# A change to a kernel

A Trainium2 kernel in raw Bass. Each change is traced through the code before it is run; then its result is given, and at the end why.

## The inputs

From the reference program:

~~~python
kernel_name = 'mk_conv_preact_d4_conv_nchw128_4a3cc7'
~~~

The reference program's inputs, by name, type and shape:

~~~text
x: float32 [8, 128, 64, 64]
L0_conv_conv_w: float32 [64, 64, 3, 3]
L0_conv_conv_b: float32 [64]
L0_conv_expand_w: float32 [64, 128]
L0_conv_concat_w: float32 [128, 64]
L0_conv_concat_b: float32 [64]
L0_conv_ln_g: float32 [64]
L0_conv_ln_b: float32 [64]
L0_conv_in_w: float32 [64, 256]
L0_conv_in_b: float32 [256]
L0_conv_conv1d_w: float32 [3, 128]
L0_conv_conv1d_b: float32 [128]
L0_conv_xproj_w: float32 [128, 36]
L0_conv_dt_w: float32 [4, 128]
L0_conv_dt_b: float32 [128]
L0_conv_A_log: float32 [128, 16]
L0_conv_D_ssm: float32 [128]
L0_conv_out_w: float32 [128, 64]
L0_conv_out_b: float32 [64]
L1_conv_w_down: float32 [128, 128, 9]
L1_conv_w_up: float32 [128, 128, 9]
L1_conv_w_right: float32 [128, 128, 9]
L1_conv_w_left: float32 [128, 128, 9]
L2_conv_w1: float32 [128, 128, 5, 1]
L2_conv_w3: float32 [128, 1, 3, 1]
L2_conv_w4: float32 [128, 3, 1, 8]
L3_conv_offset_w: float32 [27, 128, 3, 3]
L3_conv_offset_b: float32 [27]
L3_conv_dcn_w: float32 [128, 128, 3, 3]
L3_conv_dcn_b: float32 [128]
L3_conv_gamma: float32 [128]
L3_conv_beta: float32 [128]
~~~

## The kernel

This version passes the check below. Parts that the changes do not touch are left out, as marked.

~~~python
from contextlib import ExitStack
import concourse.bass as bass
import numpy as np
from concourse import mybir
F32 = mybir.dt.float32
F32R = mybir.dt.float32r
U32 = mybir.dt.uint32
ALU = mybir.AluOpType
ACT = mybir.ActivationFunctionType
AX_X = mybir.AxisListType.X
P = 128
B, H, W = 8, 64, 64
HW = H * W
CH = 512
NCH = HW // CH
ROWS = CH // W
HALF = 64
NS = 16
PADH, PADW = 3, 2
HP, WP = H + 2 * PADH, W + 2 * PADW
TAPS = 9
# ... lines 22 to 24 left out
def after(eng, sem, k, lag=0):
# ... lines 26 to 28 left out
def host_constants():
# ... lines 30 to 32 left out
    mean64[:HALF, :] = 1.0 / HALF
    centre = np.zeros((P, P), np.float32)
    for half in (0, HALF):
        centre[:HALF, half:half + HALF] = np.eye(HALF) - 1.0 / HALF
    pick = np.zeros((P, 32), np.float32)
    for k in range(64):
        pick[k, k % 32] = 1.0
    small = np.concatenate([ident, group_mean, mean64, centre, pick], axis=1)
    p = np.arange(P)
    base = np.zeros((P, 2, NCH, TAPS, 4), np.float32)
    for t in range(HW // P):
        for k in range(TAPS):
            base[:, 0, t // 4, k, t % 4] = 2 * t + p // W + k // 3
            base[:, 1, t // 4, k, t % 4] = p % W + k % 3
    return small, base.reshape(P, -1)
def group_norm_scales(nc, ctx_outer, G, summed=False):
    with ExitStack() as ctx:
        tag = G.tag
        mv = ctx.enter_context(nc.sbuf_tensor(f"gn_mv{tag}", [P, B, 2], F32))
        moments = ctx.enter_context(nc.sbuf_tensor(f"gn_moments{tag}", [P, 2, B], F32))
        mean = ctx.enter_context(nc.sbuf_tensor(f"gn_mean{tag}", [P, 2, B], F32))
        var = ctx.enter_context(nc.sbuf_tensor(f"gn_var{tag}", [P, B], F32))
        ps = ctx.enter_context(nc.psum_tensor(f"gn_ps{tag}", [P, 2, B], F32))
        (s_step, s_ps, s_std), done = G.gn_sems, G.gn_done
        S = done * (B + 8)
        G.gn_done += 1
        with nc.Block() as block:
            @block.vector
            def _(dve):
                if summed:
                    for half in (4, 2, 1):
                        if half < 4:
                            dve.wait_ge(s_step, S + 3 - half)
                        x = G.sums[:].rearrange("p b a c -> p (b a) c")
                        nc.vector.tensor_tensor(x[:, :, 0:half], x[:, :, 0:half], x[:, :, half:2 * half], ALU.add).then_inc(s_step, 1)
                    dve.wait_ge(s_step, S + 3)
                    nc.vector.tensor_scalar(moments[:].rearrange("p a b -> p b a"), G.sums[:, :, :, 0], 1.0 / HW, None,
                                            ALU.mult).then_inc(s_step, B)
                else:
                    for b in range(B):
                        nc.vector.bn_aggr(mv[:, b, :], G.stats[:, b, :, :].rearrange("p c s -> p (c s)")).then_inc(s_step, 1)
                    dve.wait_ge(s_step, S + B)
                    nc.vector.tensor_copy(moments[:, 0, :], mv[:, :, 0]).then_inc(s_step, 1)
                    nc.vector.tensor_tensor(var[:], mv[:, :, 0], mv[:, :, 0], ALU.mult).then_inc(s_step, 1)
                    dve.wait_ge(s_step, S + B + 2)
                    nc.vector.tensor_tensor(moments[:, 1, :], mv[:, :, 1], var[:], ALU.add).then_inc(s_step, 1)
                dve.wait_ge(s_ps, done + 1)
                nc.vector.tensor_copy(mean[:], ps[:]).then_inc(s_step, 1)
                dve.wait_ge(s_step, S + B + 4)
                nc.vector.tensor_tensor(var[:], mean[:, 0, :], mean[:, 0, :], ALU.mult).then_inc(s_step, 1)
                dve.wait_ge(s_step, S + B + 5)
                nc.vector.tensor_tensor(mean[:, 1, :], mean[:, 1, :], var[:], ALU.subtract).then_inc(s_step, 1)
                dve.wait_ge(s_std, done + 1)
                nc.vector.reciprocal(G.rstd[:], mv[:, :, 0]).then_inc(s_step, 1)
                dve.wait_ge(s_step, S + B + 7)
                nc.vector.scalar_tensor_tensor(G.shift[:], mean[:, 0, :], -1.0, G.rstd[:], ALU.mult, ALU.mult).then_inc(s_step, 1)
                dve.wait_ge(s_step, S + B + 8)
            @block.tensor
            def _(pe):
                pe.wait_ge(s_step, S + B + 3)
                nc.tensor.matmul(ps[:].rearrange("p a b -> p (a b)"), G.group_mean, moments[:].rearrange("p a b -> p (a b)"),
                                 start=True, stop=True).then_inc(s_ps, 1)
            @block.scalar
            def _(act):
                act.wait_ge(s_step, S + B + 6)
                nc.scalar.activation(mv[:, :, 0], mean[:, 1, :], ACT.Sqrt, bias=G.eps5[:, 0:1]).then_inc(s_std, 1)
def layer1(nc, G, outer, x1_dram):
    NG, NI, LINES = 2, G.NI, H - 1
    HALFWAY = H // 2
    MID = TAPS // 2
    INSIDE = [(k, max(0, MID - k), W - max(0, k - MID)) for k in (MID, *range(MID), *range(MID + 1, TAPS))]
    with ExitStack() as ctx:
        def sb(name, shape, dt=F32):
            return ctx.enter_context(nc.sbuf_tensor(name, shape, dt))
        def sem(name):
            return ctx.enter_context(nc.semaphore(name))
        weights2 = Layer2Weights(nc, G, outer, ctx)
        raw = sb("prop_raw", [P, TAPS * P])
        w_hi = sb("prop_w_hi", [P, 2, TAPS * P], F32R)
        w_lo = sb("prop_w_lo", [P, 2, TAPS * P], F32R)
# ... lines 113 to 127 stand in the diff
        s_added = sem("p_first_x1_added")
        XV = G.X[:].rearrange("p b (h w) -> p b h w", h=H)
        first_x1 = G.ring[:, 0:HW // (4 * P), :].rearrange("p r e -> p (r e)").rearrange("p (h w) -> p h w", h=H)
        names = ["w_down", "w_up", "w_right", "w_left"]
        def line(d, s, t):
            idx = t if d % 2 == 0 else t * -1 + (H - 1)
            if d < 2:
                return XV[:, NI * s:NI * s + NI, idx, :]
            return XV[:, NI * s:NI * s + NI, :, idx]
        with nc.Block() as block:
            @block.sync
            def _(sp):
                sp.dma_start(raw[:], G.d[names[0]]).then_inc(s_raw, 16)
                for b in range(NI, B):
                    sp.dma_start(G.X[:, b, 0:HALFWAY * W], x1_dram[:, b * HW:b * HW + HALFWAY * W]).then_inc(G.x_landed[b], 16)
                for b in range(G.KEEP, B):
                    sp.dma_start(G.X[:, b, HALFWAY * W:HW], x1_dram[:, b * HW + HALFWAY * W:(b + 1) * HW]).then_inc(s_late, 16)
                weights2.load(sp)
                sp.dma_start(first_x1[:].rearrange("p h w -> p (h w)"), x1_dram[:, 0:HW]).then_inc(G.first_x1_landed, 16)
                for d in range(1, 4):
                    sp.wait_ge(s_wlo, d)
                    sp.dma_start(raw[:], G.d[names[d]]).then_inc(s_raw, 16)
            @block.gpsimd
            def _(pool):
                for d in range(4):
                    pool.wait_ge(s_whi, d + 1)
                    pool.tensor_tensor(w_lo[:, d % 2, :], raw[:], w_hi[:, d % 2, :].bitcast(F32), ALU.subtract).then_inc(s_wlo, 1)
                clear = G.ring[0:W + 1, HW // (4 * P):, :]
                pool.memset(clear.rearrange("p r e -> p (r e)"), 0.0).then_inc(s_zero, 1)
                weights2.make(pool)
                pool.wait_ge(s_zero, 1)
                flat_clear = clear.rearrange("p r e -> p (r e)")
                second = G.table[1, 0:(W + 1) * (W + 1), :].rearrange("(y x) e -> y (x e)", x=W + 1)
                for e0 in range(0, second.shape[1], flat_clear.shape[1]):
                    n = min(flat_clear.shape[1], second.shape[1] - e0)
                    pool.dma_start(second[:, e0:e0 + n], flat_clear[:, 0:n]).then_inc(G.table_cleared, 16)
            @block.scalar
            def _(act):
                def split(d):
                    if d >= 2:
                        for s in range(NG):
                            act.wait_ge(s_conv[s], LINES * (d - 1))
                    act.wait_ge(s_raw, 16 * (d + 1))
# ... lines 171 to 179 stand in the diff
                        act.activation(x, x, ACT.Identity, bias=G.shift[:, b:b + 1],
                                       scale=G.rstd[:, b:b + 1]).then_inc(s_norm[s], 1)
                def first_sweep():
                    for s in range(NG):
                        for b in range(NI * s, NI * s + NI):
                            act.wait_ge(G.x_landed[b], 32)
                        normalise(s, 0, 2)
                        act.wait_ge(s_norm[s], NI)
                        round_line(0, 0, s)
                        if s == 0:
                            split(0)
                    for first, last in ((1, HALFWAY - 1), (HALFWAY - 1, LINES)):
                        if first > 1:
                            act.wait_ge(s_late, 16 * (B - G.KEEP))
                            split(1)
# ... lines 195 to 203 stand in the diff
                        act.wait_ge(s_new[s], LINES * d)
                        act.wait_ge(s_lo[s], H * d)
# ... lines 206 to 214 stand in the diff
                    pe.wait_ge(s_wlo, d + 1)
# ... lines 216 to 230 stand in the diff
                def rest_of_line(d, t, s):
                    dve.wait_ge(s_hi[s], t + (1 + H * d))
                    dve.tensor_tensor(lo[s], line(d, s, t), hi[s].bitcast(F32),
                                      ALU.subtract).then_inc(s_lo[s], 1)
                def add_first_x1(t):
                    dve.wait_ge(s_lo[0], t + (1 + H * 3))
                    x = line(3, 0, t)[:, 0, :]
                    dve.tensor_tensor(x, x, first_x1[:, :, t * -1 + (H - 1)], ALU.add).then_inc(s_added, 1)
                for d in range(4):
                    for s in range(NG):
                        rest_of_line(d, 0, s)
                    if d == 3:
# ... lines 243 to 254 stand in the diff
                            dve.wait_ge(s_new[s], t + LINES * d)
                            rest_of_line(d, t, s)
                            if s == 0 and d == 3:
                                add_first_x1(t - 1)
                for s in range(NG):
                    dve.wait_ge(s_lo[s], 4 * H)
                add_first_x1(H - 1)
                dve.wait_ge(s_added, H)
class Layer2Weights:
    def __init__(self, nc, G, outer, ctx):
        def sb(where, name, shape):
            return where.enter_context(nc.sbuf_tensor(name, shape, F32))
        self.G = G
        G.w7, G.edge, G.w4 = sb(outer, "l2_w7", [P, K7, P]), sb(outer, "l2_edge", [P, 4, P]), sb(outer, "l2_w4", [P, GT, P])
        self.w1, self.w3 = sb(ctx, "l2_w1", [P, K1, P]), sb(ctx, "l2_w3", [P, K3, P])
        self.w4g, self.tmp = sb(ctx, "l2_w4g", [P, GT, 8]), sb(ctx, "l2_tmp", [P, P])
        self.landed = ctx.enter_context(nc.semaphore("c_weights_landed"))
        self.made = ctx.enter_context(nc.semaphore("c_weights_made"))
    def load(self, sp):
        d = self.G.d
        sp.dma_start(self.w1[:], d["l2_w1"]).then_inc(self.landed, 16)
        sp.dma_start(self.w3[:].rearrange("p a o -> p (a o)"), d["l2_w3"].to_broadcast([P, K3 * P])).then_inc(self.landed, 16)
        sp.dma_start(self.w4g[:], d["l2_w4"]).then_inc(self.landed, 16)
    def make(self, pool):
        w7, edge, w4, w1, w3, tmp = self.G.w7, self.G.edge, self.G.w4, self.w1, self.w3, self.tmp
        pool.wait_ge(self.landed, 48)
        n = 0
        def done(ins):
            nonlocal n
            n += 1
            ins.then_inc(self.made, 1)
            pool.wait_ge(self.made, n)
        for j in range(K7):
            first = True
            for a in range(K3):
                if 0 <= j - a < K1:
                    dst = w7[:, j, :] if first else tmp[:]
                    done(pool.tensor_tensor(dst, w1[:, j - a, :], w3[:, a, :], ALU.mult))
                    if not first:
                        done(pool.tensor_tensor(w7[:, j, :], w7[:, j, :], tmp[:], ALU.add))
                    first = False
        for e, (a, b1) in enumerate([(0, 3), (0, 4), (2, 0), (2, 1)]):
            done(pool.tensor_tensor(tmp[:], w1[:, b1, :], w3[:, a, :], ALU.mult))
            done(pool.tensor_scalar(edge[:, e, :], tmp[:], -1.0, None, ALU.mult))
        for k in range(GT):
            done(pool.tensor_copy(w4[:, k, :].rearrange("p (r g) -> p r g", g=8),
                                  self.w4g[:, k:k + 1, :].to_broadcast([P, P // 8, 8])))
def load_images_and_weights(nc, G, T, x_dram, clear):
    with ExitStack() as ctx:
        def sb(name, shape, dt=F32):
            return ctx.enter_context(nc.sbuf_tensor(name, shape, dt))
        expand = sb("w_expand", [P, HALF])
        concat = sb("w_concat", [P, HALF])
        folded = sb("w_folded", [P, P])
        in_raw = sb("w_in_raw", [P, 2 * P])
        cols = sb("w_cols", [P, 16])
        xproj = sb("w_xproj", [P, 36])
        inw = sb("w_inw", [P, P])
        c1row = sb("w_c1row", [P, 3 * P])
        xdt = sb("w_xdt", [4, P])
        dtw = sb("w_dtw", [4, P])
        ps = ctx.enter_context(nc.psum_tensor("w_ps", [P, 8, P], F32))
        s_zero, s_ld, s_mm, s_v, s_hw, s_st = [ctx.enter_context(nc.semaphore(f"w0_{n}"))
                                               for n in ("zero", "landed", "products", "made", "halves_landed", "stats")]
        s_exp = ctx.enter_context(nc.semaphore("w0_exponential"))
        concat_b, ln_g, ln_b, out_b, d_ssm = (cols[:, k:k + 1] for k in range(5))
        c1w = cols[:, 5:8]
        with nc.Block() as block:
            @block.gpsimd
            def _(pool):
                for t in (T.pairs, T.low, T.direct, folded, in_raw, cols, T.bc, T.out, T.fin_b, T.dt_b):
                    flat = t[:] if len(t.shape) == 2 else t[:].rearrange("p a b -> p (a b)")
                    pool.memset(flat, 0.0).then_inc(s_zero, 1)
                pool.memset(T.one[:], 1.0).then_inc(s_zero, 1)
                pool.memset(T.minus[:], -1.0).then_inc(s_zero, 1)
                pool.memset(T.zero[:], 0.0).then_inc(s_zero, 1)
                for flat in clear:
                    pool.memset(flat, 0.0).then_inc(s_zero, 1)
                pool.wait_ge(s_zero, 13 + len(clear))
            @block.sync
            def _(sp):
                sp.dma_start(G.small[:], G.d["small"]).then_inc(s_ld, 16)
                for b in range(4):
                    sp.dma_start(G.X[:, b, :], x_dram[b]).then_inc(G.x_landed[b], 16)
# ... lines 339 to 358 left out
            def _(pe):
                pe.wait_ge(s_ld, 1000)
                pe.matmul(ps[0:HALF, 0, 0:HALF], concat[:], expand[:], start=True, stop=True).then_inc(s_mm, 1)
                pe.matmul(ps[0:HALF, 4, 0:HALF], expand[:], concat[:], start=True, stop=True).then_inc(s_mm, 1)
                pe.wait_ge(s_v, 2)
                pe.matmul(ps[:, 0, :], folded[:], G.centre, start=True, stop=True).then_inc(s_mm, 1)
                pe.matmul(ps[:, 4, 0:1], G.centre, concat_b, start=True, stop=True).then_inc(s_mm, 1)
                pe.wait_ge(s_v, 4)
                pe.matmul(ps[:, 0, :], xdt[:], dtw[:], start=True, stop=True).then_inc(s_mm, 1)
                for h in range(2):
                    pe.matmul(ps[:, 4, h:h + 1], in_raw[:, h * P:(h + 1) * P], ln_b, start=True, stop=True).then_inc(s_mm, 1)
# ... lines 370 to 374 left out
            def _(dve):
# ... lines 376 to 384 left out
                dve.tensor_copy(folded[0:HALF, 0:HALF], ps[0:HALF, 0, 0:HALF]).then_inc(s_v, 1)
                dve.tensor_copy(T.direct[0:HALF, 0:HALF], ps[0:HALF, 4, 0:HALF]).then_inc(s_v, 1)
                dve.wait_ge(s_mm, 4)
                dve.tensor_copy(T.centred[:], ps[:, 0, :]).then_inc(s_v, 1)
                dve.tensor_copy(T.centred_b[:], ps[:, 4, 0:1]).then_inc(s_v, 1)
                dve.wait_ge(s_mm, 7)
                dve.tensor_copy(T.dt[:], ps[:, 0, :]).then_inc(s_v, 1)
                dve.tensor_tensor(T.in_b[:], T.in_b[:], ps[:, 4, 0:2], ALU.add).then_inc(s_v, 1)
# ... lines 393 to 395 left out
                dve.scalar_tensor_tensor(T.scan_b[:, 0:1], c1w[:, 2:3], T.in_b[:, 0:1], T.conv1d_b[:], ALU.mult, ALU.add).then_inc(s_v, 1)
                dve.wait_ge(s_v, 9)
                dve.scalar_tensor_tensor(T.scan_b[:, 1:2], c1w[:, 1:2], T.in_b[:, 0:1], T.scan_b[:, 0:1], ALU.mult, ALU.add).then_inc(s_v, 1)
                dve.wait_ge(s_v, 10)
                dve.scalar_tensor_tensor(T.scan_b[:, 2:3], c1w[:, 0:1], T.in_b[:, 0:1], T.scan_b[:, 1:2], ALU.mult, ALU.add).then_inc(s_v, 1)
# ... lines 401 to 407 left out
                dve.tensor_tensor(T.fin_b[0:HALF, :], T.fin_b[0:HALF, :], out_b[0:HALF, :], ALU.add).then_inc(s_v, 1)
# ... lines 409 to 421 left out
def layer0(nc, G, x_dram, x1_dram, c_dram):
# ... lines 423 to 427 left out
    with ExitStack() as ctx:
        def sb(name, shape, dt=F32):
            return ctx.enter_context(nc.sbuf_tensor(name, shape, dt))
# ... lines 431 to 443 left out
        T.zero = sb("m_zero", [P, W + 2])
        xa = sb("m_xa", [P, 2, CH])
        xb = sb("m_xb", [P, 2, ROWS + 2, W])
        xn = sb("m_xn", [P, 2, ROWS + 2, W + 2])
# ... lines 448 to 468 left out
        pf = [ctx.enter_context(nc.psum_tensor(f"m_pf{i}", [P, CH], F32)) for i in range(2)]
        pB = ctx.enter_context(nc.psum_tensor("m_pB", [P, NB, CH], F32))
        pY = ctx.enter_context(nc.psum_tensor("m_pY", [P, CH], F32))
        pO = ctx.enter_context(nc.psum_tensor("m_pO", [P, CH], F32))
# ... lines 473 to 476 left out
        def sem(name):
            q = ctx.enter_context(nc.semaphore("m_" + name))
            credited.append(q)
            return q
# ... lines 481 to 484 left out
        s.dterm, s.y, s.out, s.fin, s.add = (sem(n) for n in ("dterm", "y", "out", "fin", "add"))
        s.B, s.dA, s.U, s.S, s.HC, s.sum = (sem(n) for n in ("B", "dA", "U", "S", "HC", "sum"))
# ... lines 487 to 490 left out
        s.C = [ctx.enter_context(nc.semaphore(f"m_C_landed{q}")) for q in range(4)]
        s.xa = [ctx.enter_context(nc.semaphore(f"m_xa_landed{i}")) for i in range(2)]
        s.xbl = [ctx.enter_context(nc.semaphore(f"m_xb_landed{i}")) for i in range(2)]
        s.res = [ctx.enter_context(nc.semaphore(f"m_res_landed{i}")) for i in range(2)]
        s.stored = ctx.enter_context(nc.semaphore("m_stored"))
        s.passed = ctx.enter_context(nc.semaphore("m_waits_passed"))
# ... lines 497 to 506 left out
        def front_pe(g, b, c, what):
# ... lines 508 to 516 left out
            if what in ("tap 0", "tap 1", "tap 2"):
# ... lines 518 to 523 left out
                mm = pe.matmul(pf[0][:], T.scan_in[rows, j, :], un[rows, par, j:j + CH], start=(j == 0), stop=(j == 2))
                if j == 2:
                    mm.then_inc(s.cv, 1)
# ... lines 527 to 537 left out
        def front_act(g, b, c, what):
            act, par = nc.scalar, c % 2
            if what == "norm":
# ... lines 541 to 543 left out
                def tokens(part, first, last):
                    return act.activation(xnc[part, c % 4, first:last], xa[part, par, first:last], ACT.Identity,
                                          bias=G.shift[part, bass.ds(b, 1)], scale=G.rstd[part, bass.ds(b, 1)])
                if c == NCH - 1:
                    act.activation(xnc[HALF:P, c % 4, CH - W:CH], T.zero[HALF:P, 0:W], ACT.Copy)
                    tokens(slice(0, HALF), CH - W, CH)
                    tokens(slice(0, P), 0, CH - W).then_inc(s.norm, 1)
                else:
                    tokens(slice(0, P), 0, CH).then_inc(s.norm, 1)
            if what == "halo":
                after(act, s.u, g, 1)
                after(act, s.cv, g, 2)
                act.activation(un[:, par, 0:2], T.zero[:, 0:2] if c == 0 else un[:, 1 - par, CH:CH + 2],
                               ACT.Copy).then_inc(s.halo, 1)
            if what == "pad":
# ... lines 559 to 561 left out
                def rows(part, first, last):
                    return act.activation(xn[part, par, first:last, 1:1 + W], xb[part, par, first:last, :], ACT.Identity,
                                          bias=T.shift_hw[part, bass.ds(b, 1)], scale=T.scale_hw[part, bass.ds(b, 1)])
                if c == 0:
                    act.activation(xn[HALF:P, par, 0, :], T.zero[HALF:P, :], ACT.Copy)
                    rows(slice(0, HALF), 0, ROWS)
                    rows(slice(HALF, P), 1, ROWS + 2).then_inc(s.xn, 1)
                elif c == NCH - 1:
                    act.activation(xn[HALF:P, par, ROWS + 1, :], T.zero[HALF:P, :], ACT.Copy)
# ... lines 571 to 604 left out
            if what == "round B, C":
                after(act, s.bc, g)
                after(act, s.B, 16 * g - 16, 1)
                act.activation(bcs[:, par, :], pf[0][:], ACT.Copy)
                act.wait_ge(s.c_stored, 16 * g + (16 + CREDIT - 32))
                after(act, s.blo, g, 2)
                act.activation(bcf[0:HALF + NS, par, :], pf[0][0:HALF + NS, :], ACT.Copy).then_inc(s.c_out, 1)
# ... lines 612 to 618 left out
        def front_pool(g, b, c, what):
# ... lines 620 to 632 left out
            if what == "softplus":
# ... lines 634 to 637 left out
                pool.tensor_tensor(rest[:], rest[:], ln[:], ALU.add).then_inc(s.r3, 1)
            if what == "dt":
                after(pool, s.r3, g)
                after(pool, s.xb, g)
                pool.tensor_tensor(dt[:, par, :], dt[:, par, :], rest[:], ALU.add).then_inc(s.dt, 1)
# ... lines 643 to 647 left out
        def program(eng, at, chunk, front, finish, before=lambda: None):
            def parts(n, one_ahead, two_ahead):
# ... lines 650 to 653 left out
            def image(b, last):
# ... lines 655 to 658 left out
                for c in range(NCH):
                    prev = place(c - 1) if c else (b * NCH - 1, b - 1, NCH - 1) if last else None
                    chunk(b * NCH + c, b, c, prev, lambda n: parts(n, place(c + 1), place(c + 2)))
            for n in range(NS):
                parts(n, None, (0, 0, 0))
            for n in range(NS):
                parts(n, (0, 0, 0), (1, 0, 1))
            before()
            image(0, False)
            with eng.Fori(1, B) as b:
                image(b, True)
            finish(B * NCH - 1, B - 1, NCH - 1)
        with nc.Block() as block:
            @block.sync
            def _(sp):
                def x_centre(g, b, c):
# ... lines 675 to 678 left out
                    n = CH - W * (c == NCH - 1)
                    sp.dma_start(xa[HALF:P, c % 2, 0:n], x_dram[bass.ds(b, 1), HALF:P, c * CH + W:c * CH + W + n]
                                 .rearrange("o p f -> p (o f)")).then_inc(s.xa[c % 2], 16)
                def x_hw(g, b, c):
# ... lines 683 to 686 left out
                    sp.dma_start(xb[HALF:P, c % 2, top:ROWS + 2 - bottom, :].rearrange("p h w -> p (h w)"),
                                 x_dram[bass.ds(b, 1), HALF:P, first * W:last * W]
# ... lines 689 to 695 left out
                def store(g, c):
                    after(sp, s.add, g)
# ... lines 698 to 745 left out
                with sp.Fori(1 + KEEP, B - 1) as b:
# ... lines 747 to 751 left out
                for b in range(KEEP, G.NI):
# ... lines 753 to 759 left out
            def _(pe):
                def sum_state(g, n):
# ... lines 762 to 764 left out
                    pe.matmul(pY[:], G.ident, hc[:, n % NHC, :], start=False, stop=(n == NS - 1),
                              skip_group_check=True).then_inc(s.sum, 1)
# ... lines 767 to 775 left out
                def taps(g, c):
                    out = pO[:].rearrange("p (h w) -> p h w", w=W)
# ... lines 778 to 780 left out
                    for k in range(2):
                        yield pe.matmul(out, T.low[HALF:P, k, :], xn[HALF:P, c % 2, 2:2 + ROWS, 2 * k:2 * k + W],
                                        start=False, stop=False)
                    for k in range(3):
                        yield pe.matmul(out, T.pairs[:, k, :], xn[:, c % 2, 0:ROWS, k:k + W], start=False, stop=False)
# ... lines 786 to 808 left out
            def _(act):
                after(act, s.border, 0)
                def direct_term(g, c):
                    after(act, s.y, g, 1)
                    act.activation(pY[:], xc[:, c % 2, :], ACT.Copy, scale=T.D[:, 0:1]).then_inc(s.dterm, 1)
# ... lines 814 to 823 left out
                def statistics(g, b, c):
                    after(act, s.add, g)
                    apart(act, s.passed)
                    x = res[:, c % 2, :]
                    act.activation(fin[:], x, ACT.Copy, accum_out=G.sums[:, bass.ds(b, 1), 0, c:c + 1].rearrange("p o c -> p (o c)")).then_inc(s.squares, 1)
                    after(act, s.squares, 2 * g)
                    apart(act, s.passed)
                    act.activation(fin[:], x, ACT.Square,
                                   accum_out=G.sums[:, bass.ds(b, 1), 1, c:c + 1].rearrange("p o c -> p (o c)")).then_inc(s.squares, 1)
# ... lines 833 to 850 left out
            def _(pool):
# ... lines 852 to 858 left out
                def result(g, b, c):
                    pool.wait_ge(s.res[c % 2], 8 * g + (16 - 8 * (c % 2)))
                    after(pool, s.fin, g)
                    pool.tensor_tensor(res[:, c % 2, :], res[:, c % 2, :], fin[:], ALU.add).then_inc(s.add, 1)
# ... lines 863 to 870 left out
            def _(dve):
# ... lines 872 to 875 left out
                def chunk(g, b, c, prev, parts_ahead):
# ... lines 877 to 883 left out
                    for n in range(NS):
# ... lines 885 to 891 left out
                        dve.tensor_tensor_scan(h[:, n, :], dA[:, n % NDA, :], pB[:, n % NB, :],
                                               T.zero[:, 0:1] if c == 0 else h[:, n, CH - 1:CH],
                                               ALU.mult, ALU.add).then_inc(s.S, 1)
# ... lines 895 to 899 left out
def layers2_and_3(nc, G, x1_dram, x3_dram, out):
    E = W + 1
    NT = CH // P
    NG = TAPS * NT
# ... lines 904 to 910 left out
    QUAD, QUADS = 32, P // 32
# ... lines 912 to 949 left out
    with ExitStack() as ctx:
        def sb(name, shape, dt=F32):
            return ctx.enter_context(nc.sbuf_tensor(name, shape, dt))
        def sem(name):
            return ctx.enter_context(nc.semaphore(name))
        table = G.table
        base = sb("d_base", [P, 2, NCH, NG])
# ... lines 957 to 962 left out
        with ExitStack() as ctx2:
            def sb2(name, shape, dt=F32):
                return ctx2.enter_context(nc.sbuf_tensor(name, shape, dt))
            def bank(name, shape):
                return ctx2.enter_context(nc.psum_tensor(name, shape, F32))
# ... lines 968 to 979 left out
            mask = sb2("d_mask", [P, NG])
            V, F, T1 = (sb2(f"d_{n}", [P, 2, NG]) for n in ("V", "F", "T1"))
            I = sb2("d_I", [P, 2, NG], mybir.dt.int32)
            WT = sb2("d_WT", [P, 2, 2, NG])
            J = sb2("d_J", [P, NG])
            tb = sb2("d_table_base", [P, 1])
            IDX = sb2("d_idx", [P, NCH, NG], U32)
            W4 = sb2("d_w4", [P, NCH, NG * 4])
            idx_now = sb2("d_idx_now", [P, 2, NG], U32)
            w_now = sb2("d_w_now", [P, 2, NG * 4])
# ... lines 990 to 1013 left out
            s_xn, s_conv, s_mask = sem("d_xn_ready"), sem("d_offsets_summed"), sem("d_mask")
            credited = (s_offs, s_omT, s_tabT, s_tT, s_math, s_mix, s_turn, s_samp, s_dcn, s_out, s_xn2, s_t4, s_gate,
                        s_t3, s_prod, s_x, s_st2, s_add, s_st1, s_gn, s_gm, s_sd, s_xn, s_conv, s_mask)
# ... lines 1017 to 1028 left out
            XV = G.X[:].rearrange("p b (h w) -> p b h w", h=H)
# ... lines 1030 to 1043 left out
            def passes(eng, image, end=lambda: None):
                image(Pass(-1, sampling=False))
                image(Pass(0, first=True))
                with eng.Fori(1, B - 2) as p:
# ... lines 1048 to 1051 left out
            with nc.Block() as block:
# ... lines 1053 to 1130 left out
                def _(act):
                    act.wait_ge(s_zero, 4)
                    def rows(dst, ready, p, c, above, below, side, scale, bias):
                        top, bottom = c == 0, c == NCH - 1
                        for r, k in ((0, above if top else 0), (above + ROWS, below if bottom else 0)):
                            if k:
                                act.activation(dst[:, r:r + k, :], zero[:, 0:k * dst.shape[2]].rearrange("p (h w) -> p h w", h=k),
                                               ACT.Copy)
# ... lines 1139 to 1142 left out
                        act.activation(dst[:, lo:lo + n, side:side + W], XV[:, p, first:first + n, :],
                                       ACT.Identity, bias=bias, scale=scale).then_inc(ready, 1)
                    def keep_samples(gG, k):
                        after(act, s_turn, TAPS * gG + k)
                        after(act, s_dcn, TAPS * gG + k, 3)
                        act.activation(samp[:, k % 3, :], ps_s[k % 3][:].rearrange("p t c -> p (t c)"),
                                       ACT.Copy).then_inc(s_samp, 1)
# ... lines 1150 to 1154 left out
                    def sample(s, c, k):
# ... lines 1156 to 1162 left out
                        for t in range(NT):
                            m = NT * k + t
                            r0 = act.activation(R[:, k % 3, t, :], ring[:, m % RING, 0:P], ACT.Copy,
# ... lines 1166 to 1176 left out
                    def prepare(s, n):
                        if s.preparing:
# ... lines 1179 to 1185 left out
                            if n in L_GATE:
# ... lines 1187 to 1189 left out
                                act.activation(gate[:], ps_b[:].rearrange("p t c -> p (t c)"), ACT.Copy).then_inc(s_gate, 1)
# ... lines 1191 to 1194 left out
                        if s.ahead(T_ROWS, n):
# ... lines 1196 to 1202 left out
                            after(act, s_conv, gT, 2)
                            rows(xn[:, i % 2, 0:(ROWS + 3) * E].rearrange("p (h w) -> p h w", w=E), s_xn, q, i, 2, 1, 1,
                                 norms[:, 1, 0:1], norms[:, 1, 1:2])
                        if s.preparing and n in T_TILE:
# ... lines 1207 to 1211 left out
                            act.activation(table_tile(s, m), table_bank(s, m)[:].rearrange("p t c -> p (t c)"), ACT.Copy).then_inc(s_tT, 1)
                        if s.ahead(T_OFFS, n):
                            q, i = s.ahead(T_OFFS, n)
                            gT = NCH * q + i
                            after(act, s_conv, gT)
# ... lines 1217 to 1238 left out
                def _(pe):
# ... lines 1240 to 1245 left out
                    def gate_tap(q, i, k):
# ... lines 1247 to 1252 left out
                        mm = pe.matmul(ps_b[:].rearrange("p t (h w) -> p (t h) w", w=W), w4[:, k, :],
                                       xn2[:, i % 2, PADH:PADH + ROWS, 2 * k:2 * k + W], start=(k == 0), stop=(k == GT - 1))
                        if k == GT - 1:
                            mm.then_inc(s_t4, 1)
                    def column_tap(q, i, j):
                        gL = NCH * q + i
                        o3 = ps_a[:].rearrange("p (h w) -> p h w", w=W)
# ... lines 1260 to 1263 left out
                        if j == K7 - 1:
                            for at, first, row in ((0, 0, 0), (NCH - 1, 2, ROWS - 1)):
                                if i == at:
                                    for e in range(2):
                                        y = PADH + (e if at == 0 else ROWS - 2 + e)
                                        pe.matmul(o3[:, row, :], edge[:, first + e, :], xn2[:, i % 2, y, PADW:PADW + W],
                                                  start=False, stop=False, skip_group_check=True)
                        mm = pe.matmul(o3, w7[:, j, :], xn2[:, i % 2, j:j + ROWS, PADW:PADW + W],
                                       start=(j == 0), stop=(j == K7 - 1), skip_group_check=True)
                        if j == K7 - 1:
                            mm.then_inc(s_t3, 1)
# ... lines 1275 to 1288 left out
                    def offset_tap(q, i, tap):
# ... lines 1290 to 1298 left out
                        mm = pe.matmul(ps_a[QUAD * quad:QUAD * (quad + 1), :], off_w[:, tap, :],
                                       xn[:, i % 2, at:at + ROWS * E].rearrange("p (h w) -> p h w", w=E)[:, :, 0:W],
                                       start=(tap < QUADS), stop=(tap + QUADS >= TAPS))
                        if tap == TAPS - 1:
                            mm.then_inc(s_conv, 1)
# ... lines 1304 to 1358 left out
                def _(dve):
                    def update(q, i):
# ... lines 1361 to 1369 left out
                        dve.tensor_tensor(x, x, gate[:], ALU.add).then_inc(s_x, 1)
# ... lines 1371 to 1373 left out
                    def add_x1(q, i):
                        gA = NCH * q + i
                        x = XF[:, bass.ds(CH * gA, CH)]
                        if not (isinstance(q, int) and q == 0):
                            dve.wait_ge(s_x1, 16 * gA + (16 - 16 * NCH))
                            apart(dve, s_passed_dve)
                            dve.tensor_tensor(x, x, x1[:], ALU.add).then_inc(s_add, 1)
# ... lines 1381 to 1383 left out
                    def image_norm(q, which, first, last):
# ... lines 1385 to 1398 left out
                        do(4, lambda: dve.tensor_tensor(mom[:, 1:2], mv3[:, 1:2], t3[:, 0:1], ALU.add))
# ... lines 1400 to 1409 left out
                    def next_table(s):
                        dve.wait_ge(s_math, NM * NCH * s.q + CREDIT)
                        dve.tensor_scalar(tb[:], tb[:], -1.0, float(E * E + 1), ALU.mult, ALU.add).then_inc(s_tb, 1)
                        dve.wait_ge(s_tb, s.q)
                        apart(dve, s_passed_dve)
                    def indices(q, i, first, last):
# ... lines 1416 to 1423 left out
                        do(0, lambda: dve.tensor_tensor(V[:].rearrange("p a (k t) -> p a k t", t=NT),
                                                        ps_om[:, :, 0:2 * TAPS].rearrange("p t (k a) -> p a k t", a=2),
                                                        base[:, :, i, :].rearrange("p a (k t) -> p a k t", t=NT), ALU.add))
                        do(1, lambda: dve.tensor_scalar(V[:], V[:], 0.0, float(H + 1), ALU.max, ALU.min))
# ... lines 1428 to 1431 left out
                        do(6, lambda: dve.tensor_scalar(F[:], F[:], float(H), None, ALU.min))
                        do(7, lambda: dve.tensor_tensor(WT[:, :, 1, :], V[:], F[:], ALU.subtract))
                        do(8, lambda: dve.tensor_scalar(WT[:, :, 0, :], WT[:, :, 1, :], -1.0, 1.0, ALU.mult, ALU.add))
                        do(9, lambda: dve.scalar_tensor_tensor(J[:], F[:, 0, :], float(E), F[:, 1, :], ALU.mult, ALU.add))
                        do(10, lambda: dve.tensor_scalar(IDX[:, i, :], J[:], tb[:, 0:1], None, ALU.add))
                        do(11, lambda: dve.tensor_tensor(WT[:, 0, :, :], WT[:, 0, :, :],
                                                         mask[:].unsqueeze(1).to_broadcast([P, 2, NG]), ALU.mult))
                        do(12, lambda: dve.tensor_tensor(
                            W4[:, i, :].rearrange("p (n x y) -> p n x y", x=2, y=2),
                            WT[:, 1, :, :].rearrange("p x n -> p n x").unsqueeze(3).to_broadcast([P, NG, 2, 2]),
                            WT[:, 0, :, :].rearrange("p y n -> p n y").unsqueeze(2).to_broadcast([P, NG, 2, 2]),
# ... lines 1443 to 1452 left out
                    def sample(s, c, k):
# ... lines 1454 to 1459 left out
                        for corner in range(1, 4):
                            for t in range(NT):
# ... lines 1462 to 1464 left out
                                mixed = dve.scalar_tensor_tensor(
# ... lines 1466 to 1469 left out
                                    ALU.mult, ALU.add)
# ... lines 1471 to 1498 left out
                    def image(s):
# ... lines 1500 to 1503 left out
                        if s.sampling:
                            dve.wait_ge(s_acc, NG * NCH)
                            dve.sem_inc(s_acc, -NG * NCH)
# ... lines 1507 to 1520 left out
        s_sum, s_stored = sem("b_sum"), sem("b_stored")
        with nc.Block() as block:
            @block.vector
            def _(dve):
# ... lines 1525 to 1533 left out
                for n in range(2 * B):
# ... lines 1535 to 1540 left out
                    dve.tensor_tensor(x, x, x3[:, n % 4, :], ALU.add).then_inc(s_sum, 1)
# ... lines 1542 to 1553 left out
            def _(pool):
                for n in range(2 * B):
                    b, h = n // 2, n % 2
                    if n >= 4:
                        pool.wait_ge(s_sum, n - 3)
                    pool.dma_start(x3[:, n % 4, :], x3_dram[b][:, h * HB:(h + 1) * HB]).then_inc(s_x3[n % 4], 16)
            @block.sync
            def _(sp):
                for n in range(2 * B):
                    b, h = n // 2, n % 2
                    sp.wait_ge(s_sum, n + 1)
                    sp.dma_start(out[b][:, h * HB:(h + 1) * HB], G.X[:, b, h * HB:(h + 1) * HB]).then_inc(s_stored, 16)
                sp.wait_ge(s_stored, 16 * 2 * B)
def build_program(nc, d, out):
# ... lines 1568 to 1573 left out
    with ExitStack() as ctx:
        def sb(name, shape, dt=F32):
            return ctx.enter_context(nc.sbuf_tensor(name, shape, dt))
        G.X = sb("X", [P, B, HW])
        G.stats = sb("stats", [P, B, NCH, 6])
        G.sums = sb("sums", [P, B, 2, NCH])
# ... lines 1580 to 1588 left out
        G.gn_sems = [ctx.enter_context(nc.semaphore(n)) for n in ("gn_step", "gn_group_moments", "gn_std")]
        G.gn_done = 0
        G.KEEP, G.NI, G.RING = 2, 4, 12
        G.x_landed = [ctx.enter_context(nc.semaphore(f"x_landed{b}")) for b in range(B)]
        for n, stage in (("L0", lambda: layer0(nc, G, d["x"], x1, c_rows)), ("L1", lambda: layer1(nc, G, ctx, x1)),
                         ("L2", lambda: layers2_and_3(nc, G, x1, x3, out))):
            G.tag = n
            if n == "L1":
                G.ring = sb("d_ring", [P, G.RING, 4 * P])
                G.first_x1_landed = ctx.enter_context(nc.semaphore("first_x1_landed"))
                G.table_cleared = ctx.enter_context(nc.semaphore("second_table_cleared"))
                G.table = nc.dram_tensor("corner_table", (2, (W + 1) * (W + 1) + 1, 2 * P), F32).ap()
# ... lines 1601 to 1642 left out
def kernel(**inputs):
# ... lines 1644 to 1652 left out
    return r.results[0]["out_dram"].reshape(B, P, H, W)
~~~

## The check

Each version is built for the chip and then run in the instruction-level simulator with its race detector on. The run must end, and the outputs must be finite and agree with the reference within bounds. A version can fail by a data race, a semaphore race, a deadlock, NaN or inf, wrong values, a read of memory that it has not written, or a refusal by the build. The simulator fills memory that was never written with NaN and refuses most reads of bytes that still belong to an earlier tile. The race detector takes semaphore waits and drains, with what follows from them, as order. Queue order serves between TensorE's matmuls and transposes, except in the row-tile case below; on another engine it does not order a compute instruction's write after an earlier compute instruction's read, whatever the distance. It also counts as data races, when nothing orders them, two engines on one PSUM bank and 32-partition quadrant, reads included; two matmuls from different row tiles of one tiling mode into one bank and quadrant; and two Pool instructions in which different Q7 cores both read or both write the same 16 partitions, the cores being counted from each operand's start partition. A wait on an engine's compute instruction covers its earlier compute instructions. Most reads of SBUF or PSUM bytes last written under another tensor's name are refused, padding included.

## Change 1, to the kernel above

~~~diff
--- before.py
+++ after.py
@@ -113,15 +113,12 @@
         parts = [sb(f"prop_parts{s}", [P, 2, W, NI], F32R) for s in range(NG)]
         hi = [t[:, 0, :, :].rearrange("p w i -> p i w") for t in parts]
         lo = [t[:, 1, :, :].rearrange("p w i -> p i w") for t in parts]
-        ps = [ctx.enter_context(nc.psum_tensor(f"prop_ps{s}", [P, 2, W, NI], F32)) for s in range(NG)]
-        sums = [sb(f"prop_sum{s}", [P, W, NI]) for s in range(NG)]
+        ps = [ctx.enter_context(nc.psum_tensor(f"prop_ps{s}", [P, W, NI], F32)) for s in range(NG)]
         s_zero = sem("p_zero")
         s_late = sem("p_second_halves_landed")
         s_norm = [sem(f"p_S_normed{s}") for s in range(NG)]
         s_raw, s_whi, s_wlo = sem("p_raw_landed"), sem("p_w_hi"), sem("p_w_lo")
         s_conv = [sem(f"p_conv{s}") for s in range(NG)]
-        s_half = [sem(f"p_half_copied{s}") for s in range(NG)]
-        s_sum = [sem(f"p_sum{s}") for s in range(NG)]
         s_new = [sem(f"p_new{s}") for s in range(NG)]
         s_hi = [sem(f"p_hi{s}") for s in range(NG)]
         s_lo = [sem(f"p_lo{s}") for s in range(NG)]
@@ -171,9 +168,6 @@
                     act.activation(w_hi[:, d % 2, :], raw[:], ACT.Copy).then_inc(s_whi, 1)
                 def round_line(d, t, s):
                     act.activation(hi[s], line(d, s, t), ACT.Copy).then_inc(s_hi[s], 1)
-                def copy_half(d, t, s):
-                    act.wait_ge(s_conv[s], t + LINES * d)
-                    act.activation(sums[s][:], ps[s][:, 1, :, :], ACT.Copy).then_inc(s_half[s], 1)
                 def normalise(s, first, n):
                     for b in range(NI * s, NI * s + NI):
                         x = XV[:, b, bass.ds(first, n), :].rearrange("p h w -> p (h w)")
@@ -195,9 +189,6 @@
                         with act.Fori(first, last) as t:
                             for s in range(NG):
                                 normalise(s, t + 1, 1)
-                                copy_half(0, t, s)
-                    for s in range(NG):
-                        copy_half(0, LINES, s)
                 first_sweep()
                 for d in range(1, 4):
                     for s in range(NG):
@@ -206,9 +197,6 @@
                         round_line(d, 0, s)
                     if d + 1 < 4:
                         split(d + 1)
-                    with act.Fori(1, H) as t:
-                        for s in range(NG):
-                            copy_half(d, t, s)
             @block.tensor
             def _(pe):
                 for d in range(4):
@@ -216,15 +204,14 @@
                     with pe.Fori(1, H) as t:
                         for s in range(NG):
                             pe.wait_ge(s_hi[s], t + H * d)
-                            for k, a, b in INSIDE:
-                                pe.matmul(ps[s][:, 1, a:b, :], w_lo[:, d % 2, k * P:(k + 1) * P],
-                                          parts[s][:, 0, a + k - MID:b + k - MID, :],
-                                          start=(k == MID), stop=False, skip_group_check=True)
-                            pe.wait_ge(s_lo[s], t + H * d)
-                            for k, a, b in INSIDE:
-                                mm = pe.matmul(ps[s][:, :, a:b, :], w_hi[:, d % 2, k * P:(k + 1) * P],
-                                               parts[s][:, :, a + k - MID:b + k - MID, :],
-                                               start=False, stop=(k == TAPS - 1), skip_group_check=True)
+                            for w, part in ((w_lo, 0), (w_hi, 0), (w_hi, 1)):
+                                if part == 1:
+                                    pe.wait_ge(s_lo[s], t + H * d)
+                                for k, a, b in INSIDE:
+                                    mm = pe.matmul(ps[s][:, a:b, :], w[:, d % 2, k * P:(k + 1) * P],
+                                                   parts[s][:, part, a + k - MID:b + k - MID, :],
+                                                   start=(w is w_lo and k == MID), stop=(part == 1 and k == TAPS - 1),
+                                                   skip_group_check=True)
                             mm.then_inc(s_conv[s], 1)
             @block.vector
             def _(dve):
@@ -243,12 +230,10 @@
                         dve.wait_ge(G.first_x1_landed, 16)
                     with dve.Fori(1, H) as t:
                         for s in range(NG):
-                            dve.wait_ge(s_half[s], t + LINES * d)
-                            dve.tensor_tensor(sums[s][:], ps[s][:, 0, :, :], sums[s][:], ALU.add).then_inc(s_sum[s], 1)
                             if d == 0:
                                 dve.wait_ge(s_norm[s], t * NI)
-                            dve.wait_ge(s_sum[s], t + LINES * d)
-                            inflow = sums[s][:].rearrange("p w i -> p i w")
+                            dve.wait_ge(s_conv[s], t + LINES * d)
+                            inflow = ps[s][:].rearrange("p w i -> p i w")
                             dve.scalar_tensor_tensor(hi[s], inflow, 0.0, line(d, s, t), ALU.max, ALU.add).then_inc(s_hi[s], 1)
                             dve.scalar_tensor_tensor(line(d, s, t), inflow, 0.0, line(d, s, t), ALU.max,
                                                      ALU.add).then_inc(s_new[s], 1)
~~~

### Trace

1. The hunks in order.
- Hunk 1: `ps[s]` shrinks from `[P, 2, W, NI]` (512 fp32, 2048 bytes per partition) to `[P, W, NI]` (256 fp32, 1024 bytes). `sums`, `s_half` and `s_sum` go.
- Hunk 2: ACT's `copy_half` goes, with its wait on `s_conv[s]`.
- Hunk 3: the `copy_half` calls leave the first sweep, its last line included.
- Hunk 4: the ACT loop of `copy_half` over `t` for d = 1..3 goes.
- Hunk 5: PE now runs three groups of nine matmuls, (w_lo, hi), (w_hi, hi), (w_hi, lo), all into `ps[s][:, a:b, :]`. `s_lo[s]` is awaited before the third group.
- Hunk 6: DVE drops the add into `sums[s]` and waits on `s_conv[s]` directly. Both `scalar_tensor_tensor` instructions now take `inflow` from `ps[s]` in PSUM.

2. Arithmetic of the new accumulation. With MID = 4, tap 4 gives a = 0, b = 64, so the first matmul (`w is w_lo and k == MID`, start=True) writes all 256 columns. Tap 0 gives a = 4, b = 64 and reads columns 0 to 59; tap 8 gives a = 0, b = 60 and reads columns 4 to 63. Both are in bounds. INSIDE ends with tap 8, so stop falls on the 27th matmul, and `mm` carries the increment there. The old result was the half-1 bank (w_lo·hi + w_hi·lo) plus half 0 (w_hi·hi); the new sum has the same three products. Does the start flag fall again inside the group? No: the second and third groups use `w_hi`, so start is False. Values and write coverage close.

3. Operand legality. DVE reads `inflow` (PSUM) and `line(d, s, t)` (SBUF). The Trainium skill's PSUM page allows VectorE at most one tensor input from PSUM, and each instruction has one. The output is SBUF in both. The moving operand is at most 64·4 = 256 columns, and 1 KiB of output fits a bank. This closes.

4. Removed waits on ACT. Without `copy_half`, ACT runs ahead in the first sweep and normalises line t+1 at trip t. DVE at trip t still has `dve.wait_ge(s_norm[s], t * NI)`. `normalise(s, 0, 2)` supplies NI = 4 increments for lines 0 and 1; trip 1 makes 8 for line 2; trip 62 makes 252 for line 63. DVE at t = 63 waits for 252, which matches. `split(d)` for d ≥ 2 keeps its own wait `act.wait_ge(s_conv[s], LINES * (d - 1))`, so `w_hi` is not overwritten early. `round_line(d, 0, s)` keeps `s_new[s]` ≥ 63·d and `s_lo[s]` ≥ 64·d. No deadlock arises: PE needs `s_hi` and `s_lo`, DVE needs `s_conv`, and each trip supplies the next.

5. Counts on the new DVE wait. `mm.then_inc(s_conv[s], 1)` occurs once per (d, t, s). At d = 0, t = 1 DVE waits for 1; at d = 1, t = 1 for 64; at d = 3, t = 63 for 252. PE has made exactly those. The wait covers all 27 matmuls, so the reads see a finished sum, and the DVE write of `hi[s]` follows PE's reads of `parts[s]`. The read-after-write side closes.

6. Who releases `ps[s]` for the next line? DVE at trip t issues for each s:
- X: `dve.scalar_tensor_tensor(hi[s], inflow, ...).then_inc(s_hi[s], 1)`
- Y: `dve.scalar_tensor_tensor(line(d, s, t), inflow, ...).then_inc(s_new[s], 1)`
- then `dve.wait_ge(s_new[s], t + LINES * d)` and `rest_of_line(d, t, s)`, which increments `s_lo[s]`.

PE at trip t+1 begins with `pe.wait_ge(s_hi[s], t + H * d)`. Take d = 0, s = 0. `round_line(0, 0, 0)` brings `s_hi[0]` to 1, releasing PE trip 1. X of DVE trip 1 brings it to 2, which is exactly what PE trip 2 awaits. The first matmul of trip 2, with start=True, then writes `ps[0]`. Y of DVE trip 1 is issued after X and reads the same `ps[0]`. Does anything order Y before that matmul?

7. Candidates for that order.
- `s_hi[0]` ≥ 2 covers X and what precedes it on DVE, not the later Y.
- `s_lo[0]` ≥ 2 would cover Y, since `rest_of_line` follows the `s_new` wait. PE takes it only when `part == 1`, after 18 matmuls have already written `ps[0]`.
- Between PE's trips 1 and 2 on s = 0 stands its trip 1 on s = 1, which waits for `s_hi[1]` ≥ 1 and `s_lo[1]` ≥ 1. Those come from line 0, before the DVE loop, and say nothing of Y for s = 0.
- PE has no wait on `s_new` in the printed lines of this loop.

So no semaphore orders Y's read against the next write.

8. The same at other trips. At t = 32, d = 1, PE trip 33 awaits `s_hi[0]` ≥ 33 + 64 = 97, which X of DVE trip 32 supplies (64 + 1 + 32). Y of trip 32 is again uncovered. PE's intervening s = 1 trip 32 waits for `s_lo[1]` ≥ 96, made by DVE trip 31. The last X (t = 63) has no later matmul in its sweep; the next sweep begins through `round_line`, which waits on `s_new`, so that boundary is ordered. The gap stands at trips 1 to 62 of every sweep, for both s.

9. Was this covered before? Formerly X and Y read `sums[s]`. The reads of `ps[s]` were the ACT copy and the DVE add, both finished before X through the `s_sum` wait, so `s_hi` released the bank correctly. Moving both reads to PSUM leaves `s_hi` one instruction too early. Per the Trainium skill's PSUM page, a TensorE write and a VectorE access to one bank and quadrant at once is also a collision, and the hardware does not arbitrate.

10. Shared bank. Each `ps[s]` is now half a bank. If the two were placed in one bank, DVE reading `ps[0]` would also meet PE writing `ps[1]`. The placement is not settled by the printed lines, so nothing rests on it. It would be the same kind of fault.

11. Weighing. Values, counts, bounds and operand rules close. The fault of steps 6 to 8 is unordered on every schedule, beginning with PE trip 2 against Y of DVE trip 1, both on `ps[0]`. A detector that takes only waits and drains as order should report it at the second line of the first sweep, before any output exists. The forecast is a data race on PSUM.

Verdict before the run: it fails with a data race (chance of passing: 3 in 100).

### Result

The version failed with a data race.

~~~text
PsumBankConflict: PSUM bank conflict (core 0): PE WRITE(prop_ps0) and the earlier DVE READ(prop_ps0) both use PSUM bank 0, partitions 0-31, and nothing orders them: the earlier instruction is DVE instruction #2227 and engine PE is only synchronized with DVE instructions through #2226.
Prior Instruction I-10120 : DVE TensorScalarPtr out=[dt.float32@X_set:R[DVE_tmp_10118][[32768, 128], [4096, 4], [1, 64]]] in=[dt.float32@prop_ps0_set:[[256, 128], [1, 4], [4, 64]], 0, dt.float32@X_set:R[DVE_tmp_10118][[32768, 128], [4096, 4], [1, 64]]] op0=AluOpType.max reverse0=False op1=AluOpType.add reverse1=False apply_transpose=False is_tensor_scalar_addr=False is_scalar_tensor_tensor=True is_tensor_tensor_scan=False negate_second_output=False  update:S[p_new0]++1
Current Instruction I-9835 :  PE Matmult wait:S[p_hi0]>=R[PE_PE___fori_9829_i_snap_9832] out=[dt.float32@prop_ps0_set:[[256, 128], [1, 256]]] in=[dt.float32r@prop_parts0_set:[[512, 128], [1, 256]], dt.float32r@prop_w_lo_set+512:[[2304, 128], [1, 128]]] start_tensor_calc=True stop_tensor_calc=False tile_size=(128, 128) tile_position=(0, 0) 
~~~

## Trying a fix

Steps 6 to 8 found this. DVE #2227 is Y, the `prop_ps0` read that increments `p_new0`; PE's `p_hi0` wait covers DVE only through #2226, X. The start matmul I-9835 then writes bank 0. A wait on `s_new[s]` must precede the first group.

~~~diff
--- before.py
+++ after.py
@@ -205,4 +205,5 @@
                         for s in range(NG):
                             pe.wait_ge(s_hi[s], t + H * d)
+                            pe.wait_ge(s_new[s], t + (LINES * d - 1))
                             for w, part in ((w_lo, 0), (w_hi, 0), (w_hi, 1)):
                                 if part == 1:
~~~

Line t needs `s_new[s]` at t - 1 + 63·d: 0 at the start, 63·d at t = 1 of later sweeps, both already supplied. Y of line t - 1 needs from PE only the earlier `s_conv`, so no cycle forms, and the next increment follows this wait through `s_conv`. The half-bank placement of step 10 remains a risk, but a shared bank should have been reported earlier, at PE's first `ps[1]` group against X. Chance of passing: 90 in 100.

The patched version passed the check.

The run confirms that a wait on `s_new[s]` closes the reported gap; the patched version was not run on a chip. The patch cures the fault, and the added order is needed. It gives up only the overlap of Y with the next line's first 18 matmuls on the same `ps[s]`. The direct PSUM reads and the single accumulator stay. No other printed place needs the same mend.

## Why change 1 failed

A bank is free for the next start matmul only after its last reader, and a semaphore wait on a compute instruction's increment covers that instruction and the engine's earlier compute instructions, never a later one on the same queue. The check's order rule decides this. Before the change both `scalar_tensor_tensor` reads took SBUF `sums[s]`, and the `s_sum[s]` wait stood before them.

A chip could be harmed wherever the two accesses overlap in time: the Trainium skill's PSUM page says the pair raises `PSUM_COLLISION`, and a colliding reader mostly gets wrong data.

The trace in hindsight. The forecast was right. Step 6 decided it by asking who releases `ps[s]`; step 7 ruled out `s_hi`, `s_lo` and the intervening `s` = 1 trip. The recounts hold: 18 matmuls before the `s_lo` wait, 97 = 64 + 1 + 32 at d = 1, trip 32, and 252 for the last `s_norm` and `s_conv` waits. Step 2's "half-1 bank" is loose wording: the two old halves of `ps[s]` together filled one 2 KiB bank.

Step 10's doubt about a shared bank is not the reported fault, since both accesses name `prop_ps0`. The patched version still has DVE reading `ps[0]` at trip t unordered against PE writing `ps[1]` at that trip, so its pass indicates separate banks.

To carry over. When a change moves several reads from an SBUF copy to PSUM directly, check that what TensorE waits for before it next writes the bank covers the last of those reads, not only the first. The increment may stand on that read itself or on a later instruction ordered after it.
